# A change to a kernel

A Trainium2 kernel in raw Bass. Each change is traced through the code before it is run; then its result is given, and at the end why.

## The inputs

From the reference program:

~~~python
kernel_name = 'mk_seq_postln_d1_jaxref_r4_cb6094'
_drawn_inputs = setup_inputs
def setup_inputs(seed: int=0):
    np.random.seed(seed)
    _w = jnp.asarray
    def _L0_attn_setup():
        import jax, jax.numpy as jnp
        import numpy as np
        B, T, D = (4, 1024, 256)
        def _rmsnorm(y, w):
            return y * jax.lax.rsqrt(jnp.mean(y * y, axis=-1, keepdims=True) + 1e-06) * w
        key = jax.random.key(seed)
        ks = jax.random.split(key, 6)
        std = np.sqrt(2.0 / D).astype(np.float32)
        return {'x': jax.random.normal(ks[0], (B, T, D), dtype=jnp.float32), 'Wr': jax.random.normal(ks[1], (D, D), dtype=jnp.float32) * std, 'Wk': jax.random.normal(ks[2], (D, D), dtype=jnp.float32) * std, 'Wv': jax.random.normal(ks[3], (D, D), dtype=jnp.float32) * std, 'Wo': jax.random.normal(ks[4], (D, D), dtype=jnp.float32) * std, 'decay': jnp.ones((D,), dtype=jnp.float32) * 0.99, 'ln_w': jnp.ones((D,), dtype=jnp.float32)}
    _L0_attn_in = _L0_attn_setup()
    def _L0_ffn_setup():
        import jax, jax.numpy as jnp
        import numpy as np
        def _binarize(w):
            alpha = jax.lax.stop_gradient(jnp.mean(jnp.abs(w), axis=1, keepdims=True))
            bw = alpha * jnp.sign(w)
            return w + jax.lax.stop_gradient(bw - w)
        key = jax.random.key(seed)
        k1, k2, k3, k4, k5 = jax.random.split(key, 5)
        D, H = (256, 1024)
        x = jax.random.normal(k1, (64, 196, D), dtype=jnp.float32)
        w1 = jax.random.normal(k2, (H, D), dtype=jnp.float32) * 0.02
        b1 = jax.random.normal(k3, (H,), dtype=jnp.float32) * 0.02
        w2 = jax.random.normal(k4, (D, H), dtype=jnp.float32) * 0.02
        b2 = jax.random.normal(k5, (D,), dtype=jnp.float32) * 0.02
        return {'x': x, 'w1': w1, 'b1': b1, 'w2': w2, 'b2': b2}
    _L0_ffn_in = _L0_ffn_setup()
    _d = {'L0_attn_x': _L0_attn_in['x'], 'L0_attn_Wr': _L0_attn_in['Wr'], 'L0_attn_Wk': _L0_attn_in['Wk'], 'L0_attn_Wv': _L0_attn_in['Wv'], 'L0_attn_Wo': _L0_attn_in['Wo'], 'L0_attn_decay': _L0_attn_in['decay'], 'L0_attn_ln_w': _L0_attn_in['ln_w'], 'L0_ffn_w1': _L0_ffn_in['w1'], 'L0_ffn_b1': _L0_ffn_in['b1'], 'L0_ffn_w2': _L0_ffn_in['w2'], 'L0_ffn_b2': _L0_ffn_in['b2']}
    _x0 = _d['L0_attn_x']
    _d['L0_attn_x'] = jax.random.normal(jax.random.fold_in(jax.random.key(seed), 1), (8, 2048, 256), dtype=_x0.dtype)
    del _x0
    return _d
def setup_inputs(seed=0):
    import zlib
    import numpy as np
    out = dict(_drawn_inputs(seed))
    spreads = {'L0_attn_decay': (0.9900000095367432, 0.2), 'L0_attn_ln_w': (1.0, 0.2)}
    factors = {'L0_ffn_b1': 8.0, 'L0_ffn_b2': 2.923}
    for name, (base, spread) in spreads.items():
        noise = np.random.default_rng([zlib.crc32(name.encode()), seed]).standard_normal(out[name].shape)
        drawn = base * np.exp(spread * noise) if base else spread * noise
        out[name] = jnp.asarray(drawn.astype(out[name].dtype))
    for name, factor in factors.items():
        out[name] = (out[name] * factor).astype(out[name].dtype)
    return out
~~~

## The kernel

This version passes the check below. Parts that the changes do not touch are left out, as marked.

~~~python
import concourse.bass as bass
from concourse import mybir
from contextlib import ExitStack
P = 128
def postln_layer_kernel(nc, x, Wr, Wk, Wv, Wo, decay, ln_w, w1, b1, w2, b2, out):
    fp32, fp16, bf16 = mybir.dt.float32, mybir.dt.float16, mybir.dt.bfloat16
    ALU, ACT, AX = mybir.AluOpType, mybir.ActivationFunctionType, mybir.AxisListType
    B, T, D = x.shape
    H = w1.shape[0]
    CH = 512
    CPB = T // CH
    NCH = B * CPB
    TT = CH // P
    DC = D // P
    HC = H // P
    TOP = 16384.0
# ... lines 17 to 20 left out
    TINY = 1e-30
    EPS_RMS, EPS_LN = 1e-6, 1e-5
# ... lines 23 to 25 left out
    out_v = out.rearrange("b (c tt p) d -> (b c) p tt d", c=CPB, p=P)
    ctx = ExitStack()
    with ctx:
        def sb(name, shape, dt=fp32):
            return ctx.enter_context(nc.sbuf_tensor(name, shape, dt))
        def sem(name):
            return ctx.enter_context(nc.semaphore(name))
        ident = sb("ident", [P, P])
        ident16 = sb("ident16", [P, P], fp16)
        ones_col = sb("ones_col", [P, 1])
        ones_sq = sb("ones_sq", [P, P])
# ... lines 37 to 39 left out
        wo_hi = sb("wo_hi", [P, DC, D], fp16)
        wo_lo = sb("wo_lo", [P, DC, D], fp16)
        wo_inv = sb("wo_inv", [P, 1])
        w1T = sb("w1T", [P, DC, H], fp16)
# ... lines 44 to 50 stand in the diff
        w_inv = sb("w_inv", [P, 3])
        proj_in = sb("proj_in", [P, 3, DC, D])
        wo_in = sb("wo_in", [P, DC, D])
        w1_in = sb("w1_in", [P, HC, D])
# ... lines 55 to 64 left out
        alpha1 = sb("alpha1", [P, HC])
        alpha2 = sb("alpha2", [P, DC])
# ... lines 67 to 72 stand in the diff
        r_tanh = sb("r_tanh", [P, DC, CH])
        k_sb = sb("k_sb", [P, DC, CH])
        kvg = sb("kvg", [P, DC, CH])
        state = [sb(f"state{n}", [P, DC, CH]) for n in range(2)]
# ... lines 77 to 79 left out
        bounds = sb("bounds", [P, DC + 1])
# ... lines 81 to 93 left out
        res = [sb(f"res{n}", [P, TT, D]) for n in range(CPB)]
        x1_st = sb("x1_st", [P, 2, TT, D], fp16)
        x1_t = sb("x1_t", [P, 2, TT, DC, P], fp16)
        x1_hi, x1_lo = x1_t[:, 0], x1_t[:, 1]
# ... lines 98 to 104 stand in the diff
        z_rstd = sb("z_rstd", [P, TT])
        z_neg = sb("z_neg", [P, TT])
        z_shift = sb("z_shift", [P, TT])
        warm = sb("warm", [P, 1])
# ... lines 109 to 114 stand in the diff
        ps_f = ctx.enter_context(nc.psum_tensor("ps_f", [P, 2, CH], fp32))
        ps_r = ctx.enter_context(nc.psum_tensor("ps_r", [P, 3, CH], fp32))
        ps_s = ctx.enter_context(nc.psum_tensor("ps_s", [P, CH], fp32))
        f1_bank = [ps_f[:, 0, :], ps_f[:, 1, :], ps_r[:, 2, :]]
# ... lines 119 to 130 stand in the diff
        s_small_in, s_decay_in = sem("small_in_s"), sem("decay_in_s")
        s_zeroed, s_ident, s_const = sem("zeroed_s"), sem("ident_s"), sem("const_s")
        s_wmax, s_wsum = sem("wmax_s"), sem("wsum_s")
        s_setup_pe, s_setup_ev, s_setup_v, s_setup_a = (sem(n) for n in ("setup_pe", "setup_ev", "setup_v", "setup_a"))
        s_sgn, s_sgn2, s_wcopy, s_ready = sem("sgn_s"), sem("sgn2_s"), sem("wcopy_s"), sem("weights_ready_s")
        s_winv, s_wscl, s_proj_hi, s_alpha = sem("winv_s"), sem("wscl_s"), sem("proj_hi_s"), sem("alpha_s")
        s_clip = sem("clip_s")
# ... lines 138 to 144 stand in the diff
        s_scan, s_y, s_ysq, s_ysqs = sem("scan_s"), sem("y_s"), sem("ysq_s"), sem("ysqs_s")
        s_yq, s_yq2, s_yscl, s_yinv, s_yinv2, s_yh, s_yl = (sem(n) for n in (
            "yq_s", "yq2_s", "yscl_s", "yinv_s", "yinv2_s", "yh_s", "yl_s"))
        s_bounds, s_xbounds = sem("bounds_s"), sem("xbounds_s")
        s_sums, s_root = sem("sums_s"), sem("root_s")
        s_o, s_ms, s_rms, s_u = sem("o_s"), sem("ms_s"), sem("rms_s"), sem("u_s")
        s_ust, s_umv, s_uve, s_urstd = sem("ust_s"), sem("umv_s"), sem("uve_s"), sem("urstd_s")
        s_x1, s_t1, s_x1h, s_x1l, s_x1t = sem("x1_s"), sem("t1_s"), sem("x1h_s"), sem("x1l_s"), sem("x1t_s")
# ... lines 153 to 159 stand in the diff
        def stand_alone(eng):
            eng.sem_inc(s_passed[eng is nc.vector], 1)
# ... lines 162 to 170 left out
        def banks(t):
            return t.rearrange("p a (b d) -> p (a b) d", d=D)
        def tile_groups(left):
            n = HC // 2 if left > 2 else 1
# ... lines 175 to 181 stand in the diff
            def load(c, b, j):
                sp.dma_start(x_in[j][:, :, :], x_v[c]).then_inc(s_x_in[j], 16)
            for n in range(CPB):
                sp.sem_inc(s_stored[n], 16)
            sp.sem_inc(s_zout, TT)
            sp.sem_inc(s_xt, 16)
# ... lines 188 to 197 left out
            def transpose(dst, src):
                return sp.dma_start(dst[:, :, :, :, :].rearrange("p s tt dc t -> p (s tt dc) t"),
                                    src[:, :, :, :].rearrange("p s tt d -> p (s tt d)"), transpose=True)
            def step(i, b, j, left):
# ... lines 202 to 204 left out
                if left > 2:
                    sp.wait_ge(s_x1l, i + 2)
                    sp.wait_ge(s_f1, HC * i + HC)
                    sp.sem_inc(s_issued, 1)
                    transpose(x1_t, x1_st).then_inc(s_x1t, 16)
                if left > 3:
                    sp.wait_ge(s_xl, i + 4)
# ... lines 212 to 222 stand in the diff
                for tt in range(TT):
                    for dc in range(DC):
                        last = nc.tensor.transpose(banks(dst)[:, tt, dc * P:(dc + 1) * P],
                                                   src[:, tt, dc * P:(dc + 1) * P], ident[:, :])
# ... lines 227 to 233 left out
            def R(c, first, looped=True, ecs=range(DC), slot=0, ms=range(3)):
# ... lines 235 to 238 left out
                for ec in ecs:
                    for m in ms:
# ... lines 241 to 251 left out
                        for w, xx in ((proj_hi, x_split[slot][0]), (proj_hi, x_split[slot][1]),
                                      (proj_lo, x_split[slot][0])):
                            for dc in range(DC):
                                last = nc.tensor.matmul(ps_r[:, m, :], w[:, m, dc, ec * P:(ec + 1) * P],
                                                        xx[:, :, dc, :], start=(n == 0), stop=(n == 3 * DC - 1))
                                n += 1
                        last.then_inc(s_proj, 1)
            def O(c, k, last_chunk=False):
                dst = o_last if last_chunk else o_tok
                pe.wait_ge(s_ysqs, c + 1)
                for tt in range(TT):
                    last = nc.tensor.matmul(ps_s[:, tt:tt + 1], y_sqs[:, tt * P:(tt + 1) * P], ones_col[:, :],
                                            start=True, stop=True)
                last.then_inc(s_sums, 1)
# ... lines 266 to 272 stand in the diff
                    n = 0
                    for dc in range(DC):
                        for yy, w in ((y_hi, wo_hi), (y_hi, wo_lo), (y_lo, wo_hi)):
# ... lines 276 to 282 stand in the diff
                    pe.wait_ge(s_gelu, HC * c)
                transposes(ps_f[:, :, :], res[j], c).then_inc(s_t1, 1)
            def F1(c, left, tiles=range(HC), moved=False, gates=2):
                if moved:
                    pe.wait_ge(s_x1t, 16 * c + 16)
                pe.wait_ge(s_x1h, c + 1)
                pe.wait_ge(s_x1l, c + 1)
                for hc in tiles:
                    if hc == 0 and moved:
                        pe.wait_ge(s_gelu, HC * c)
                    if hc == NF - 1:
                        pe.wait_ge(s_r, DC * c + DC * min(left, gates))
                    if hc >= NF:
                        pe.wait_ge(s_gelu, HC * c + hc - NF + 1)
                    for dc in range(DC):
                        for n, xx in enumerate((x1_hi, x1_lo)):
                            last = nc.tensor.matmul(f1_bank[hc % NF], w1T[:, dc, hc * P:(hc + 1) * P],
                                                    xx[:, :, dc, :], start=(dc == 0 and n == 0),
# ... lines 301 to 307 stand in the diff
                pe.wait_ge(s_ysq, 2 * c + 2)
                if left > 3:
                    pe.wait_ge(s_xtmp, c + 2)
                nc.tensor.matmul(ps_bounds[:, 0:DC], ones_16[:, :], bounds_16[:, 0:DC], start=True,
                                 stop=True).then_inc(s_bounds, 1)
            def sum_wmax(dst, m, n, maxima):
# ... lines 314 to 343 stand in the diff
                    for ec in range(DC):
                        last = nc.tensor.transpose(proj_bank[n][:, dc * D + ec * P:dc * D + (ec + 1) * P],
                                                   proj_in[:, n, ec, dc * P:(dc + 1) * P], ident[:, :])
                last.then_inc(s_setup_pe, 1)
# ... lines 348 to 374 left out
            def prologue():
# ... lines 376 to 413 left out
                sum_wmax(ps_wmax[:, 5:6], 5, 1, 6)
                F1(0, NCH, range(NF))
# ... lines 416 to 436 stand in the diff
                    F1(i + 1, left - 1, range(2, 3), True)
# ... lines 438 to 448 stand in the diff
                    F1(i + 1, left - 1, range(2, HC))
            steps_of(pe, prologue, step)
        @block.scalar
        def _(act):
# ... lines 453 to 480 left out
            def x1h(c, nth):
                act.wait_ge(s_t1, nth)
                nc.scalar.activation(flat(x1_hi), banks(ps_f[:, :, :]), ACT.Copy, scale=X1S).then_inc(s_x1h, 1)
            def gelu(c, tiles=range(HC)):
                for hc in tiles:
                    act.wait_ge(s_f1, HC * c + hc + 1)
# ... lines 487 to 500 stand in the diff
                act.wait_ge(s_gelu, HC * c + part.stop)
                nc.scalar.activation(hid_hi[:, part, :], hid[:, part, :], ACT.Copy,
                                     scale=hid_scale[:, :]).then_inc(s_hh, part.stop - part.start)
            act.dma_start(dec_c[:, 0, :], decay.rearrange("(c p) -> p c", p=P),
                          allow_slow_non_contiguous=True).then_inc(s_decay_in, 16)
            act.dma_start(lnw_c[:, :], ln_w.rearrange("(c p) -> p c", p=P),
# ... lines 507 to 516 stand in the diff
            for n in range(3):
                act.wait_ge(s_setup_pe, n + 1)
                act.wait_ge(s_wscl, n + 1)
                nc.scalar.activation(proj_hi[:, n].rearrange("p c e -> p (c e)"), proj_bank[n], ACT.Copy,
                                     scale=w_scl[:, n:n + 1]).then_inc(s_proj_hi, 1)
            def clip_table(n):
                cols = slice(n * CH, (n + 1) * CH)
# ... lines 524 to 535 left out
            def alphas1():
                act.wait_ge(s_w1_in, 16)
                for hc in range(HC):
                    nc.scalar.activation(abs_w1[:, hc, :], w1_in[:, hc, :], ACT.Abs,
                                         accum_out=alpha1[:, hc:hc + 1]).then_inc(s_alpha, 1)
            def alphas2():
                act.wait_ge(s_w2_in, 16)
                for dc in range(DC):
                    nc.scalar.activation(abs_w2[:, dc, :], w2_in[:, dc, :], ACT.Abs,
                                         accum_out=alpha2[:, dc:dc + 1]).then_inc(s_alpha, 1)
            def w1_copies():
# ... lines 547 to 552 stand in the diff
                    dst = w2T[:, half * 4:half * 4 + 4, :].rearrange("p a d -> p (a d)")
                    nc.scalar.activation(dst, ps_o[:, half, :].bitcast(fp16), ACT.Copy).then_inc(s_wcopy, 1)
            def prologue():
# ... lines 556 to 561 stand in the diff
                clip_table(1)
                r_gates(0, 0, (1,))
                signs(w1_in, w1_sgn, s_w1_in, s_sgn)
                ysq(0)
                r_gates(1, 1, (0,))
# ... lines 567 to 572 stand in the diff
                ysq(1)
                xh(2, 2)
                alphas2()
                clip_table(2)
                yh(1)
# ... lines 578 to 594 stand in the diff
                if left > 3:
# ... lines 596 to 602 stand in the diff
                    gelu(i + 1, range(0, 3))
# ... lines 604 to 609 stand in the diff
                    if left > 2:
# ... lines 611 to 613 left out
                    for part in tile_groups(left - 1):
                        if part.start > 3 or left == 2:
                            gelu(i + 1, range(part.start, part.stop))
# ... lines 617 to 630 stand in the diff
                                               scalar=x_scl[:, j, 0:1], in1=flat(x_split[slot][0]), op0=ALU.mult,
# ... lines 632 to 638 stand in the diff
                nc.vector.tensor_reduce(y_q[:, 0:1], ps_bounds[:, 0:DC], AX.X, ALU.add).then_inc(s_yq, 1)
                dve.wait_ge(s_yq, c + 1)
                nc.vector.tensor_scalar(y_q[:, 1:2], y_q[:, 0:1], 1.0 / YTOP ** 2, TINY, ALU.mult,
                                        ALU.max).then_inc(s_yq2, 1)
# ... lines 643 to 668 left out
            def mean_sq(c):
                dve.wait_ge(s_sums, c + 1)
                nc.vector.tensor_scalar(ms[:, :], ps_s[:, 0:TT], 1.0 / D, 4.0 * EPS_RMS, ALU.mult,
# ... lines 672 to 679 stand in the diff
            def ustats(c):
                for tt in range(TT):
                    dve.wait_ge(s_u, TT * c + tt + 1)
                    nc.vector.bn_stats(u_st[:, tt, :], u[:, tt, :]).then_inc(s_ust, 1)
# ... lines 684 to 706 left out
            def hl(c, part, tail=None):
                if tail is None:
                    dve.wait_ge(s_hh, HC * c + (HC // 2 if part.stop <= HC // 2 else HC))
                elif part.start in POOL_TILES:
                    dve.wait_ge(s_hh_odd, len(POOL_TILES) * tail + POOL_TILES.index(part.start) + 1)
                else:
                    dve.wait_ge(s_hh, HC * (NCH - 2) + len(ACT_TILES) * tail + ACT_TILES.index(part.start) + 1)
# ... lines 714 to 728 stand in the diff
                    nc.vector.bn_aggr(z_mv[:, tt, :], z_st[:, tt, :]).then_inc(s_zmv, 1)
            chain = sem("dve_setup_chain")
# ... lines 731 to 735 left out
            def proj_scale(n):
                nc.vector.tensor_reduce(w_max[:, n:n + 1], proj_in[:, n], AX.XY, ALU.max,
                                        apply_absolute_value=True).then_inc(s_wmax, 1)
# ... lines 739 to 745 stand in the diff
            take_xbound(0, 0)
# ... lines 747 to 791 left out
            def hidden_scale():
                dve.wait_ge(s_wsum, 5)
                link(nc.vector.tensor_scalar_max(w_max[:, 5:6], ps_wmax[:, 5:6], TINY))
                link(nc.vector.reciprocal(w_scl[:, 5:6], w_max[:, 5:6]))
                nc.vector.tensor_scalar_mul(hid_scale[:, :], w_scl[:, 5:6], HTOP).then_inc(s_ready, 1)
# ... lines 797 to 803 stand in the diff
                kvs(0, 0, 0)
# ... lines 805 to 809 left out
                wo_split_lo()
# ... lines 811 to 817 stand in the diff
                mean_sq(0)
# ... lines 819 to 828 left out
                clip_min(3)
# ... lines 830 to 836 stand in the diff
                    residual1(i + 1, (j + 1) % CPB, o_tok if left > 2 else o_last)
                if left > 3:
                    take_xbound(i + 3, (j + 3) % CPB)
# ... lines 840 to 844 left out
                if left > 2:
                    kvs(i + 2, (j + 2) % CPB, 0)
# ... lines 847 to 856 stand in the diff
                elif left > 1:
                    for part in parts[2:5]:
                        hl(i, part, 0)
# ... lines 860 to 875 stand in the diff
            steps_of(dve, prologue, step)
        @block.gpsimd
# ... lines 878 to 887 stand in the diff
            def y_unscale(c):
                nc.gpsimd.tensor_tensor(y_inv[:, 0:1], y_q[:, 1:2], half_one[:, :], ALU.pow).then_inc(s_yinv, 1)
                pool.wait_ge(s_yinv, c + 1)
                nc.gpsimd.tensor_tensor(y_inv[:, 1:2], y_inv[:, 0:1], wo_inv[:, :], ALU.mult).then_inc(s_yinv2, 1)
            def ysqs(c):
                pool.wait_ge(s_ysq, 2 * c + 2)
                nc.gpsimd.tensor_tensor(y_sqs[:, :], y_sq[:, 0, :], y_sq[:, 1, :], ALU.add).then_inc(s_ysqs, 1)
# ... lines 895 to 911 left out
            def root_z(c):
                pool.wait_ge(s_zmv, TT * c + TT)
                pool.wait_ge(s_zout, TT * c + TT)
                stand_alone(pool)
                nc.gpsimd.tensor_scalar(z_ve[:, :], z_mv[:, :, 1], EPS_LN, 1.0, ALU.add, ALU.mult).then_inc(s_zve, 1)
                pool.wait_ge(s_zve, c + 1)
                nc.gpsimd.tensor_tensor(z_rstd[:, :], z_ve[:, :], neg_half[:, :], ALU.pow).then_inc(s_zrstd, 1)
                nc.gpsimd.tensor_scalar(z_neg[:, :], z_mv[:, :, 0], -1.0, 1.0, ALU.mult, ALU.mult).then_inc(s_zneg, 1)
# ... lines 920 to 925 stand in the diff
            nc.gpsimd.memset(ones_sq[:, :], 1.0)
            nc.gpsimd.memset(ones_16[:, :], 1.0)
            nc.gpsimd.memset(neg_half[:, :], -0.5)
            nc.gpsimd.memset(neg_one[:, :], -1.0)
# ... lines 930 to 950 left out
            def prologue():
# ... lines 952 to 962 left out
                y_scale(1)
# ... lines 964 to 986 stand in the diff
_OUTS = [((8, 2048, 256), 'float32')]
# ... lines 988 to 1005 left out
~~~

## The check

Each version is built for the chip and then run in the instruction-level simulator with its race detector on. The run must end, and the outputs must be finite and agree with the reference within bounds. A version can fail by a data race, a semaphore race, a deadlock, NaN or inf, wrong values, a read of memory that it has not written, or a refusal by the build. The simulator fills memory that was never written with NaN and refuses most reads of bytes that still belong to an earlier tile.

## Change 1, to the kernel above

~~~diff
--- before.py
+++ after.py
@@ -44,7 +44,10 @@
         w2T = sb("w2T", [P, HC, D], fp16)
         f1_scale = sb("f1_scale", [P, HC])
         b1c = sb("b1c", [P, HC])
-        b2c = sb("b2c", [P, DC])
+        b2_row = sb("b2_row", [P, TT, D])
+        alpha2_row = sb("alpha2_row", [P, TT // 2, D])
+        diag = sb("diag", [P, DC, P])
+        x_sq = sb("x_sq", [P, TT, D], bf16)
         hid_scale = sb("hid_scale", [P, 1])
         decay_f = sb("decay_f", [P, DC, CH])
         clip_g = sb("clip_g", [P, DC, T])
@@ -67,6 +70,7 @@
         hid_bound = sb("hid_bound", [P, 2, HC])
         x_in = [sb(f"x_in{n}", [P, TT, D]) for n in range(CPB)]
         x_scl = sb("x_scl", [P, CPB, 5])
+        x_root = sb("x_root", [P, 1])
         x_st = sb("x_st", [P, 2, TT, D], fp16)
         x_t = sb("x_t", [P, 2, TT, DC, P], fp16)
         x_hi, x_lo = x_t[:, 0], x_t[:, 1]
@@ -98,7 +102,6 @@
         hid = sb("hid", [P, HC, CH])
         hid_hi = sb("hid_hi", [P, HC, CH], fp16)
         hid_lo = sb("hid_lo", [P, HC, CH], fp16)
-        z_t = sb("z_t", [P, DC, CH])
         z_st = sb("z_st", [P, TT, 6])
         z_mv = sb("z_mv", [P, TT, 2])
         z_ve = sb("z_ve", [P, TT])
@@ -109,6 +112,7 @@
         neg_one = sb("neg_one", [P, 1])
         neg_half = sb("neg_half", [P, TT])
         half_one = sb("half_one", [P, 1])
+        z_t = w1_in[:, 0:TT, :]
         abs_w1 = hid[:, 0:HC // 2, :].rearrange("p a (b d) -> p (a b) d", d=D)
         abs_w2 = hid[:, HC // 2:HC, :].rearrange("p (c a) t -> p c (a t)", c=DC)
         ps_o = ctx.enter_context(nc.psum_tensor("ps_o", [P, 2, CH], fp32))
@@ -119,12 +123,14 @@
         NF = len(f1_bank)
         proj_bank = [ps_o[:, 0, :], ps_o[:, 1, :], ps_f[:, 0, :]]
         o_tok = ps_o[:, :, :].rearrange("p a (b d) -> p (a b) d", d=D)
+        z_bank = [t[:, n, 0:D] for t in (ps_o, ps_r) for n in range(2)]
         o_last = ps_r[:, 0:2, :].rearrange("p a (b d) -> p (a b) d", d=D)
         x_bank, x_split = [ps_r, ps_o], [(x_hi, x_lo), (x1_hi, x1_lo)]
         ps_bounds = ps_s[:, TT:TT + DC + 1]
         bounds_16 = bounds[:, :].bitcast(bf16)[:, 1::2]
         ps_wmax = ps_s[:, TT + DC + 1:TT + DC + 7]
         ps_womax = ps_f[:, 0, 0:2]
+        ps_arow = ps_s[:, CH - D:CH]
         w_max_16 = w_max[:, :].bitcast(bf16)[:, 1::2]
         s_proj_in = [sem(f"proj_in_s{n}") for n in range(3)]
         s_wo_in, s_w1_in, s_w2_in = (sem(n) for n in ("wo_in_s", "w1_in_s", "w2_in_s"))
@@ -138,7 +144,7 @@
         s_lnw, s_wo_hi = sem("lnw_s"), sem("wo_hi_s")
         s_passed = [sem("passed_pool_s"), sem("passed_dve_s")]
         s_x_in = [sem(f"x_in_s{n}") for n in range(CPB)]
-        s_xmax, s_xscl, s_xun = sem("xmax_s"), sem("xscl_s"), sem("xun_s")
+        s_xscl, s_xun = sem("xscl_s"), sem("xun_s")
         s_xtmp = sem("xtmp_s")
         s_tx, s_xh, s_xl, s_xt = sem("tx_s"), sem("xh_s"), sem("xl_s"), sem("xt_s")
         s_proj, s_r, s_kg, s_kvg = sem("proj_s"), sem("r_s"), sem("kg_s"), sem("kvg_s")
@@ -153,7 +159,9 @@
         s_hh_odd = sem("hh_odd_s")
         s_issued = sem("issued_s")
         s_f1, s_gelu, s_hh, s_hl = sem("f1_s"), sem("gelu_s"), sem("hh_s"), sem("hl_s")
-        s_f2, s_zt, s_t2, s_zadd = sem("f2_s"), sem("zt_s"), sem("t2_s"), sem("zadd_s")
+        s_f2, s_zmul, s_x1b, s_zadd = sem("f2_s"), sem("zmul_s"), sem("x1b_s"), sem("zadd_s")
+        s_diag, s_arow = sem("diag_s"), sem("arow_s")
+        s_xsq, s_xroot = sem("xsq_s"), sem("xroot_s")
         s_zst, s_zmv, s_zve, s_zrstd, s_zout = sem("zst_s"), sem("zmv_s"), sem("zve_s"), sem("zrstd_s"), sem("zout_s")
         s_zneg, s_zshift = sem("zneg_s"), sem("zshift_s")
         s_stored = [sem(f"stored_s{n}") for n in range(CPB)]
@@ -175,7 +183,7 @@
             return [slice(h, h + n) for h in range(0, HC, n)]
         POOL_TILES = [1, 3]
         ACT_TILES = [h for h in range(HC) if h not in POOL_TILES]
-        quarter = [slice(0, HC // 4), slice(HC // 4, HC // 2)]
+        pairs = [slice(h, h + 2) for h in range(0, HC, 2)]
         block = ctx.enter_context(nc.Block())
         @block.sync
         def _(sp):
@@ -212,11 +220,16 @@
                     sp.wait_ge(s_proj, 6 * i + 18)
                     sp.sem_inc(s_issued, 1)
                     transpose(x_t, x_st).then_inc(s_xt, 16)
-                sp.wait_ge(s_zout, TT * i + 2 * TT)
-                sp.dma_start(out_v[i], res[j][:, :, :]).then_inc(s_stored[j], 16)
+                if left > 1:
+                    sp.wait_ge(s_zout, TT * i + 2 * TT)
+                    sp.dma_start(out_v[i], res[j][:, :, :]).then_inc(s_stored[j], 16)
+                else:
+                    for half in (slice(0, 2), slice(2, TT)):
+                        sp.wait_ge(s_zout, TT * i + TT + half.stop)
+                        sp.dma_start(out_v[i][:, half], res[j][:, half, :]).then_inc(s_stored[j], 16)
             steps_of(sp, lambda: None, step)
             for n in range(CPB):
-                sp.wait_ge(s_stored[n], 16 + 16 * B)
+                sp.wait_ge(s_stored[n], 16 + 16 * B + (16 if n == CPB - 1 else 0))
         @block.tensor
         def _(pe):
             def transposes(dst, src, c):
@@ -266,7 +279,7 @@
                 pe.wait_ge(s_yh, c + 1)
                 pe.wait_ge(s_yl, c + 1)
                 if k >= 2 and not last_chunk:
-                    pe.wait_ge(s_zadd, c - 1)
+                    pe.wait_ge(s_zmul, 2 * c - 2)
                 elif k == 1:
                     pe.wait_ge(s_wcopy, 4)
                 for tt in range(TT):
@@ -276,7 +289,8 @@
                             last = nc.tensor.matmul(dst[:, tt, :], yy[:, dc, tt * P:(tt + 1) * P], w[:, dc, :],
                                                     start=(n == 0), stop=(n == 3 * DC - 1))
                             n += 1
-                last.then_inc(s_o, 1)
+                    if tt % 2:
+                        last.then_inc(s_o, 1)
             def T1(c, j, first):
                 pe.wait_ge(s_x1, TT * c + TT)
                 if not first:
@@ -301,7 +315,7 @@
                                                     stop=(dc == DC - 1 and n == 1))
                     last.then_inc(s_f1, 1)
             def sum_xbound(c):
-                pe.wait_ge(s_xmax, c + 1)
+                pe.wait_ge(s_xsq, c + 1)
                 nc.tensor.matmul(ps_bounds[:, DC:DC + 1], ones_16[:, :], bounds_16[:, DC:DC + 1], start=True,
                                  stop=True).then_inc(s_xbounds, 1)
             def sum_bounds(c, left):
@@ -314,30 +328,40 @@
                 pe.wait_ge(s_wmax, maxima)
                 nc.tensor.matmul(dst, ones_16[:, :], w_max_16[:, m:m + n], start=True,
                                  stop=True).then_inc(s_wsum, 1)
-            def F2(c, left, groups):
-                if groups[0].start == 0:
+            def F2(c, left, pieces):
+                if 0 in pieces[0][0] and pieces[0][1].start == 0:
                     if left > 2:
                         pe.wait_ge(s_u, TT * c + 2 * TT)
                     else:
-                        pe.wait_ge(s_zadd, c)
-                for tiles in groups:
-                    for dc in range(DC):
-                        for hc in tiles:
-                            if dc == 0:
-                                pe.wait_ge(s_hl, HC * c + hc + 1)
-                            for n, hh in enumerate((hid_hi, hid_lo)):
-                                last = nc.tensor.matmul(ps_o[:, dc, :], w2T[:, hc, dc * P:(dc + 1) * P],
-                                                        hh[:, hc, :], start=(hc == 0 and n == 0),
-                                                        stop=(hc == HC - 1 and n == 1))
+                        pe.wait_ge(s_zmul, 2 * c)
+                for tiles, hcs in pieces:
+                    for hc in hcs[::2]:
+                        if tiles[0] == 0:
+                            pe.wait_ge(s_hl, HC * c + hc + 2)
+                        for tt in tiles:
+                            for h in (hc, hc + 1):
+                                for n, hh in enumerate((hid_hi, hid_lo)):
+                                    last = nc.tensor.matmul(o_tok[:, tt, :], hh[:, h, tt * P:(tt + 1) * P],
+                                                            w2T[:, h, :], start=(h == 0 and n == 0),
+                                                            stop=(h == HC - 1 and n == 1))
+                    if tiles[-1] % 2:
+                        last.then_inc(s_f2, 1)
+            def F2_last(c):
+                pe.wait_ge(s_zmul, 2 * c)
+                for hc in range(HC):
+                    pe.wait_ge(s_hl, HC * c + hc + 1)
+                    for tt in range(TT):
+                        for n, hh in enumerate((hid_hi, hid_lo)):
+                            last = nc.tensor.matmul(z_bank[tt], hh[:, hc, tt * P:(tt + 1) * P], w2T[:, hc, :],
+                                                    start=(hc == 0 and n == 0), stop=(hc == HC - 1 and n == 1))
                         if hc == HC - 1:
                             last.then_inc(s_f2, 1)
-            def T2(c):
-                pe.wait_ge(s_zt, DC * c + DC)
-                for tt in range(TT):
-                    for dc in range(DC):
-                        last = nc.tensor.transpose(o_tok[:, tt, dc * P:(dc + 1) * P],
-                                                   z_t[:, dc, tt * P:(tt + 1) * P], ident[:, :])
-                last.then_inc(s_t2, 1)
+            def alpha2_to_row():
+                pe.wait_ge(s_diag, 1)
+                for dc in range(DC):
+                    last = nc.tensor.matmul(ps_arow[:, dc * P:(dc + 1) * P], ones_sq[:, :], diag[:, dc, :],
+                                            start=True, stop=True)
+                last.then_inc(s_arow, 1)
             def proj_transposes(n):
                 pe.wait_ge(s_proj_in[n], 16)
                 for dc in range(DC):
@@ -416,21 +440,23 @@
                 pe.wait_ge(s_ready, 2)
                 sum_xbound(3)
                 F1(0, NCH, range(NF, HC))
+                pe.wait_ge(s_xtmp, 4)
+                alpha2_to_row()
                 pe.wait_ge(s_gelu, 6)
                 R(2, False, looped=False, ecs=(0,), ms=(2,))
                 R(2, False, looped=False, ecs=(1,))
             def step(i, b, j, left):
-                if left > 2:
-                    F2(i, left, (range(0, HC // 2), range(HC // 2, HC)))
+                odd = [((1,), range(0, HC)), ((3,), range(0, HC))]
+                if left > 2:
+                    F2(i, left, [((0, 2), range(0, HC))] + odd)
+                elif left > 1:
+                    F2(i, left, [((0, 2), range(0, 2))])
+                    T1(i + 1, (j + 1) % CPB, False)
+                    F2(i, left, [((0, 2), range(2, HC))] + odd)
                 else:
-                    F2(i, left, (range(0, 1), range(1, 2)))
-                if left == 2:
-                    T1(i + 1, (j + 1) % CPB, False)
-                if left < 3:
-                    F2(i, left, [range(h, h + 2) for h in range(2, HC, 2)])
+                    F2_last(i)
                 if left > 1:
                     F1(i + 1, left - 1, range(0, 2), left > 2)
-                T2(i)
                 if left > 2:
                     pe.wait_ge(s_ms, i + 2)
                     sum_bounds(i + 2, left)
@@ -438,11 +464,10 @@
                     mid = HC - 2 if left > 3 else HC // 2 + 1
                     F1(i + 1, left - 1, range(3, mid), True)
                     O(i + 2, 2, last_chunk=left == 3)
-                    F1(i + 1, left - 1, range(mid, HC - 1), True)
+                    F1(i + 1, left - 1, range(mid, HC), True)
                     if left > 4:
                         pe.wait_ge(s_ms, i + 3)
                         sum_xbound(i + 4)
-                    F1(i + 1, left - 1, range(HC - 1, HC), True)
                     if left > 3:
                         R(i + 3, False)
                 elif left > 1:
@@ -487,14 +512,17 @@
                     nc.scalar.activation(hid[:, hc, :], f1_bank[hc % NF], ACT.Gelu,
                                          bias=b1c[:, hc:hc + 1],
                                          scale=f1_scale[:, hc:hc + 1]).then_inc(s_gelu, 1)
-            def zt(c):
-                for dc in range(DC):
-                    act.wait_ge(s_f2, DC * c + dc + 1)
-                    nc.scalar.activation(z_t[:, dc, :], ps_o[:, dc, :], ACT.Identity, bias=b2c[:, dc:dc + 1],
-                                         scale=alpha2[:, dc:dc + 1]).then_inc(s_zt, 1)
-            def norm2(c, j):
+            def xsq(c, b, j, first=False):
+                act.wait_ge(s_x_in[j], 16 * b + 16)
+                if not first:
+                    act.wait_ge(s_xbounds, c)
+                nc.scalar.activation(x_sq[:, :, :], x_in[j][:, :, :], ACT.Square,
+                                     accum_out=bounds[:, DC:DC + 1]).then_inc(s_xsq, 1)
+            def norm2(c, j, last=False):
                 act.wait_ge(s_zshift, c + 1)
                 for tt in range(TT):
+                    if last and tt == 2:
+                        act.wait_ge(s_zshift, c + 2)
                     nc.scalar.activation(res[j][:, tt, :], res[j][:, tt, :], ACT.Identity,
                                          bias=z_shift[:, tt:tt + 1], scale=z_rstd[:, tt:tt + 1]).then_inc(s_zout, 1)
             def hh(c, part):
@@ -507,10 +535,11 @@
                           allow_slow_non_contiguous=True).then_inc(s_small_in, 16)
             act.dma_start(b1c[:, :], b1.rearrange("(c p) -> p c", p=P),
                           allow_slow_non_contiguous=True).then_inc(s_small_in, 16)
-            act.dma_start(b2c[:, :], b2.rearrange("(c p) -> p c", p=P),
-                          allow_slow_non_contiguous=True).then_inc(s_small_in, 16)
+            act.dma_start(b2_row[:, :, :], b2.rearrange("(o n d) -> o n d", o=1, n=1).to_broadcast(
+                [P, TT, D])).then_inc(s_small_in, 16)
             act.wait_ge(s_decay_in, 16)
             nc.scalar.activation(dec_c[:, 1, :], dec_c[:, 0, :], ACT.Sigmoid).then_inc(s_setup_a, 1)
+            xsq(0, 0, 0, first=True)
             act.wait_ge(s_setup_v, 1)
             nc.scalar.activation(dec_c[:, 2, :], dec_c[:, 1, :], ACT.Ln).then_inc(s_setup_a, 1)
             xh(0, 0)
@@ -547,6 +576,10 @@
                 act.wait_ge(s_setup_pe, 5)
                 for dc in range(DC):
                     nc.scalar.activation(w1T[:, dc, :], ps_f[:, dc, :].bitcast(fp16), ACT.Copy).then_inc(s_wcopy, 1)
+            def take_alpha2_row():
+                act.wait_ge(s_arow, 1)
+                for n in range(TT // 2):
+                    nc.scalar.activation(alpha2_row[:, n, :], ps_arow, ACT.Copy)
             def w2_copies():
                 act.wait_ge(s_setup_pe, 6)
                 for half in range(2):
@@ -556,6 +589,7 @@
                 act.wait_ge(s_setup_a, 2)
                 act.wait_ge(s_const, 1)
                 clip_table(0)
+                xsq(1, 0, 1)
                 r_gates(0, 0, (0,))
                 wo_split_hi()
                 xh(1, 1, slot=1)
@@ -567,6 +601,7 @@
                 yh(0)
                 w1_copies()
                 r_gates(1, 1, (1,))
+                xsq(2, 0, 2)
                 alphas1()
                 signs(w2_in, w2_sgn, s_w2_in, s_sgn2)
                 act.wait_ge(s_ysqs, 1)
@@ -578,17 +613,18 @@
                 clip_table(3)
                 w2_copies()
                 x1h(0, 1)
+                xsq(3, 0, 3)
                 nc.scalar.activation(warm[:, :], ones_col[:, :], ACT.Gelu)
                 act.wait_ge(s_ready, 1)
                 gelu(0)
+                take_alpha2_row()
                 act.wait_ge(s_ready, 2)
                 hh(0, tile_groups(NCH)[0])
-                act.wait_ge(s_alpha, HC + DC + 1)
             def step(i, b, j, left):
                 if left > 2:
                     r_gates(i + 2, (j + 2) % CPB, (0,))
+                    hh(i, tile_groups(left)[1])
                     x1h_rows(i + 1, (j + 1) % CPB)
-                    hh(i, tile_groups(left)[1])
                     r_gates(i + 2, (j + 2) % CPB, (1,))
                 elif left > 1:
                     x1h(i + 1, 2)
@@ -596,7 +632,6 @@
                     xh_rows(i + 3, (j + 3) % CPB)
                 if left > 2:
                     ysq(i + 2, (0,))
-                zt(i)
                 if left > 2:
                     ysq(i + 2, (1,))
                 if left > 3:
@@ -604,6 +639,8 @@
                     yh(i + 2)
                     gelu(i + 1, range(3, HC - 2))
                     hh(i + 1, tile_groups(left - 1)[0])
+                    if left > 4:
+                        xsq(i + 4, b + 1, j)
                     gelu(i + 1, range(HC - 2, HC))
                     norm2(i, j)
                 elif left > 1:
@@ -617,14 +654,10 @@
                         if part.start in ACT_TILES:
                             hh(i + 1, part)
                 if left < 4:
-                    norm2(i, j)
+                    norm2(i, j, left == 1)
             steps_of(act, prologue, step)
         @block.vector
         def _(dve):
-            def xmax(c, b, j):
-                dve.wait_ge(s_x_in[j], 16 * b + 16)
-                nc.vector.tensor_reduce(bounds[:, DC:DC + 1], x_in[j][:, :, :], AX.XY, ALU.max,
-                                        apply_absolute_value=True).then_inc(s_xmax, 1)
             def xl(c, j, slot=0):
                 dve.wait_ge(s_xh, c + 1)
                 nc.vector.scalar_tensor_tensor(out=flat(x_split[slot][1]), in0=banks(x_bank[slot][:, 0:DC, :]),
@@ -632,7 +665,7 @@
                                                op1=ALU.subtract).then_inc(s_xl, 1)
             def take_xbound(c, j):
                 dve.wait_ge(s_xbounds, c + 1)
-                nc.vector.tensor_scalar(x_scl[:, j, 1:2], ps_bounds[:, DC:DC + 1], TINY, 1.0 / TOP, ALU.max,
+                nc.vector.tensor_scalar(x_scl[:, j, 1:2], ps_bounds[:, DC:DC + 1], TINY, 1.0 / TOP ** 2, ALU.max,
                                         ALU.mult).then_inc(s_xtmp, 1)
             def take_bounds(c):
                 dve.wait_ge(s_bounds, c + 1)
@@ -672,8 +705,9 @@
                                         ALU.add).then_inc(s_ms, 1)
             def residual1(c, j, src=o_tok):
                 dve.wait_ge(s_rms, c + 1)
-                dve.wait_ge(s_o, c + 1)
                 for tt in range(TT):
+                    if tt % 2 == 0:
+                        dve.wait_ge(s_o, 2 * c + tt // 2 + 1)
                     nc.vector.scalar_tensor_tensor(out=u[:, tt, :], in0=src[:, tt, :], scalar=rms[:, tt:tt + 1],
                                                    in1=x_in[j][:, tt, :], op0=ALU.mult,
                                                    op1=ALU.add).then_inc(s_u, 1)
@@ -714,15 +748,39 @@
                 nc.vector.scalar_tensor_tensor(out=hid_lo[:, part, :], in0=hid[:, part, :], scalar=hid_scale[:, :],
                                                in1=hid_hi[:, part, :], op0=ALU.mult,
                                                op1=ALU.subtract).then_inc(s_hl, part.stop - part.start)
+            def zmul(c):
+                for half in range(2):
+                    dve.wait_ge(s_f2, 2 * c + half + 1)
+                    nc.vector.tensor_tensor(z_t[:, 2 * half:2 * half + 2, :], o_tok[:, 2 * half:2 * half + 2, :],
+                                            alpha2_row[:, :, :], ALU.mult).then_inc(s_zmul, 1)
             def zadd(c, j):
-                dve.wait_ge(s_t2, c + 1)
-                nc.vector.tensor_tensor(res[j][:, :, :], o_tok[:, :, :], res[j][:, :, :], ALU.add).then_inc(s_zadd, 1)
-            def zstats(c, j, between=None):
+                dve.wait_ge(s_zmul, 2 * c + 2)
+                dve.wait_ge(s_x1b, 16 * c + 16)
+                nc.vector.tensor_tensor(res[j][:, :, :], z_t[:, :, :], res[j][:, :, :], ALU.add).then_inc(s_zadd, 1)
+            def diagonal():
+                dve.wait_ge(s_alpha, HC + DC + 1)
+                for dc in range(DC):
+                    last = nc.vector.tensor_scalar(diag[:, dc, :], ident[:, :], alpha2[:, dc:dc + 1], None, ALU.mult)
+                last.then_inc(s_diag, 1)
+            def z_last(c, j):
+                dve.wait_ge(s_x1b, 16 * c + 16)
+                dve.wait_ge(s_zneg, c)
+                for tt in range(TT):
+                    dve.wait_ge(s_f2, 2 * c + tt + 1)
+                    nc.vector.tensor_tensor(z_t[:, tt, :], z_bank[tt], alpha2_row[:, 0, :], ALU.mult).then_inc(s_zmul, 1)
+                    dve.wait_ge(s_zmul, 2 * c + tt + 1)
+                    nc.vector.tensor_tensor(res[j][:, tt, :], z_t[:, tt, :], res[j][:, tt, :], ALU.add).then_inc(s_zadd, 1)
+                    dve.wait_ge(s_zadd, c + tt + 1)
+                    nc.vector.bn_stats(z_st[:, tt, :], res[j][:, tt, :]).then_inc(s_zst, 1)
+                    if tt % 2:
+                        dve.wait_ge(s_zst, TT * c + tt + 1)
+                        stand_alone(dve)
+                        for t in (tt - 1, tt):
+                            nc.vector.bn_aggr(z_mv[:, t, :], z_st[:, t, :]).then_inc(s_zmv, 1)
+            def zstats(c, j):
                 dve.wait_ge(s_zadd, c + 1)
                 for tt in range(TT):
                     nc.vector.bn_stats(z_st[:, tt, :], res[j][:, tt, :]).then_inc(s_zst, 1)
-                if between is not None:
-                    mean_sq(between)
                 dve.wait_ge(s_zst, TT * c + TT)
                 stand_alone(dve)
                 for tt in range(TT):
@@ -739,7 +797,6 @@
                 dve.wait_ge(s_wsum, n + 1)
                 link(nc.vector.tensor_scalar(w_inv[:, n:n + 1], ps_wmax[:, n:n + 1], TINY, 1.0 / TOP, ALU.max, ALU.mult))
                 nc.vector.reciprocal(w_scl[:, n:n + 1], w_inv[:, n:n + 1]).then_inc(s_wscl, 1)
-            xmax(0, 0, 0)
             dve.wait_ge(s_decay_in, 16)
             dve.wait_ge(s_setup_a, 1)
             nc.vector.tensor_scalar_max(dec_c[:, 1, :], dec_c[:, 1, :], CLIP_DEC).then_inc(s_setup_v, 1)
@@ -797,7 +854,6 @@
                 nc.vector.tensor_scalar(alpha2[:, :], alpha2[:, :], w_max[:, 5:6], 1.0 / (H * HTOP), ALU.mult,
                                         ALU.mult).then_inc(s_alpha, 1)
             def prologue():
-                xmax(1, 0, 1)
                 wo_maxima()
                 take_xbound(1, 1)
                 dve.wait_ge(s_clip, DC)
@@ -811,7 +867,6 @@
                 take_bounds(0)
                 dve.wait_ge(s_clip, 2 * DC)
                 kvs(1, 1, 0)
-                xmax(2, 0, 2)
                 yl(0)
                 scans(1, 1, 0)
                 kvs(1, 1, 1)
@@ -830,7 +885,7 @@
                 x1l(0)
                 mean_sq(1)
                 hidden_scale()
-                xmax(3, 0, 3)
+                diagonal()
             def step(i, b, j, left):
                 parts = tile_groups(left)
                 if left > 1:
@@ -847,10 +902,9 @@
                 if left > 1:
                     norm1(i + 1, b + (j + 1) // CPB, (j + 1) % CPB)
                 if left > 2:
-                    for part in quarter:
+                    for part in pairs:
                         hl(i, part)
                     x1l_rows(i + 1, (j + 1) % CPB)
-                    hl(i, parts[1])
                     scans(i + 2, (j + 2) % CPB, 0)
                     kvs(i + 2, (j + 2) % CPB, 1)
                     scans(i + 2, (j + 2) % CPB, 1)
@@ -860,16 +914,20 @@
                     x1l(i + 1)
                     for part in parts[5:]:
                         hl(i, part, 0)
+                if left > 1:
+                    zmul(i)
+                if left > 2:
+                    take_bounds(i + 2)
                 if left > 3:
                     xl_rows(i + 3, (j + 3) % CPB)
                 if left > 2:
-                    take_bounds(i + 2)
-                zadd(i, j)
-                if left > 2:
                     yl(i + 2)
-                zstats(i, j, i + 2 if left > 2 else None)
-                if left > 4:
-                    xmax(i + 4, b + 1, j)
+                    mean_sq(i + 2)
+                if left > 1:
+                    zadd(i, j)
+                    zstats(i, j)
+                else:
+                    z_last(i, j)
                 if left == 2:
                     for part in tile_groups(left - 1):
                         hl(i + 1, part, 1)
@@ -878,10 +936,21 @@
         def _(pool):
             def scales(c, j):
                 pool.wait_ge(s_xtmp, c + 1)
-                nc.gpsimd.tensor_tensor(x_scl[:, j, 0:1], x_scl[:, j, 1:2], neg_one[:, :], ALU.pow).then_inc(s_xscl, 1)
+                nc.gpsimd.tensor_tensor(x_scl[:, j, 0:1], x_scl[:, j, 1:2], neg_half[:, 0:1], ALU.pow).then_inc(s_xscl, 1)
             def unscales(c, j):
+                pool.wait_ge(s_xscl, c + 1)
+                nc.gpsimd.tensor_tensor(x_root[:, :], x_scl[:, j, 0:1], x_scl[:, j, 1:2], ALU.mult).then_inc(s_xroot, 1)
+                pool.wait_ge(s_xroot, c + 1)
                 nc.gpsimd.tensor_tensor(x_scl[:, j, 2:5], w_inv[:, :],
-                                        x_scl[:, j, 1:2].to_broadcast([P, 3]), ALU.mult).then_inc(s_xun, 1)
+                                        x_root[:, :].to_broadcast([P, 3]), ALU.mult).then_inc(s_xun, 1)
+            def x1b(c, j, moved, first=False):
+                if moved:
+                    pool.wait_ge(s_x1t, 16 * c + 16)
+                if not first:
+                    pool.wait_ge(s_x1b, 16 * c)
+                pool.wait_ge(s_x1l, c + 1)
+                pool.sem_inc(s_issued, 1)
+                pool.dma_start(res[j][:, :, :], b2_row[:, :, :], accum_op=ALU.add).then_inc(s_x1b, 16)
             def y_scale(c):
                 pool.wait_ge(s_yq2, c + 1)
                 nc.gpsimd.tensor_tensor(y_scl[:, :], y_q[:, 1:2], neg_half[:, 0:1], ALU.pow).then_inc(s_yscl, 1)
@@ -920,6 +989,21 @@
                 pool.wait_ge(s_zrstd, c + 1)
                 pool.wait_ge(s_zneg, c + 1)
                 nc.gpsimd.tensor_tensor(z_shift[:, :], z_neg[:, :], z_rstd[:, :], ALU.mult).then_inc(s_zshift, 1)
+            def root_z_half(c, half):
+                cols = slice(2 * half, 2 * half + 2)
+                pool.wait_ge(s_zmv, TT * c + 2 * half + 2)
+                pool.wait_ge(s_zout, TT * c + TT)
+                stand_alone(pool)
+                nc.gpsimd.tensor_scalar(z_ve[:, cols], z_mv[:, cols, 1], EPS_LN, 1.0, ALU.add,
+                                        ALU.mult).then_inc(s_zve, 1)
+                pool.wait_ge(s_zve, c + half + 1)
+                nc.gpsimd.tensor_tensor(z_rstd[:, cols], z_ve[:, cols], neg_half[:, cols], ALU.pow).then_inc(s_zrstd, 1)
+                nc.gpsimd.tensor_scalar(z_neg[:, cols], z_mv[:, cols, 0], -1.0, 1.0, ALU.mult,
+                                        ALU.mult).then_inc(s_zneg, 1)
+                pool.wait_ge(s_zrstd, c + half + 1)
+                pool.wait_ge(s_zneg, c + half + 1)
+                nc.gpsimd.tensor_tensor(z_shift[:, cols], z_neg[:, cols], z_rstd[:, cols],
+                                        ALU.mult).then_inc(s_zshift, 1)
             nc.gpsimd.memset(ident[:, :], 0.0).then_inc(s_zeroed, 1)
             nc.gpsimd.memset(ident16[:, :], 0.0).then_inc(s_zeroed, 1)
             nc.gpsimd.memset(ones_col[:, :], 1.0)
@@ -964,23 +1048,28 @@
                 y_unscale(1)
                 ysqs(1)
                 root_rms(1)
+                x1b(0, 0, False, True)
             def step(i, b, j, left):
                 if left > 3:
                     scales(i + 3, (j + 3) % CPB)
                     unscales(i + 3, (j + 3) % CPB)
                 if left > 1:
                     root_u(i + 1)
-                if left > 2:
+                    x1b(i + 1, (j + 1) % CPB, left > 2)
+                if left > 2:
+                    ysqs(i + 2)
                     y_scale(i + 2)
                     y_unscale(i + 2)
-                if left > 2:
-                    ysqs(i + 2)
                 if left > 2:
                     root_rms(i + 2)
                 if left in (2, 3):
                     for h in POOL_TILES:
                         hh_odd(i + 1, slice(h, h + 1))
-                root_z(i)
+                if left > 1:
+                    root_z(i)
+                else:
+                    for half in range(2):
+                        root_z_half(i, half)
             steps_of(pool, prologue, step)
 _INS = ['L0_attn_x', 'L0_attn_Wr', 'L0_attn_Wk', 'L0_attn_Wv', 'L0_attn_Wo', 'L0_attn_decay', 'L0_attn_ln_w',
         'L0_ffn_w1', 'L0_ffn_b1', 'L0_ffn_w2', 'L0_ffn_b2']
~~~

### Trace

1. Hunks in order.
   - Buffers: `b2c` becomes `b2_row` (4 KiB); `alpha2_row`, `diag`, `x_sq` and `x_root` are added; `z_t` becomes a view of `w1_in`.
   - PSUM views `z_bank` and `ps_arow` are added, the latter in bank `ps_s`.
   - `s_xmax`, `s_zt` and `s_t2` go; `s_xsq`, `s_xroot`, `s_zmul`, `s_x1b`, `s_diag` and `s_arow` come.
   - SP: the last store is split in two.
   - PE: `O` increments `s_o` twice per chunk; `F2` is token-major; `F2_last` and `alpha2_to_row` are new; `T2` goes; `F1` calls are merged.
   - ACT: `xsq`, `take_alpha2_row` and halved `norm2` are added; `zt` goes; `hh` moves before `x1h_rows`.
   - DVE: `zmul`, `diagonal` and `z_last` are added; `pairs` replaces `quarter`; `take_bounds` and `mean_sq` move.
   - Pool: square-root scales, the accumulating DMA `x1b` and `root_z_half` are added; `ysqs(i + 2)` moves ahead of `y_scale(i + 2)`.

2. Space: growth is 4+2+1+2 KiB less the 4 KiB of `z_t`, about 5 KiB per partition. The full total is not printed. `z_t` over `w1_in` is first written by `zmul(0)`, after `F2(0)`. That needs hidden values computed from w1T, so the sign and absolute-value reads of `w1_in` in the ACT prologue are behind it.

3. Does the new x bound keep the values right? `bounds[:, DC]` holds the sum of squares per partition, and the ones matmul sums it over partitions. The scale is (S/TOP²)^-0.5 = TOP/√S. `x_root` = q^-0.5·q = √q, its inverse. For 131072 normal values √S is about 362, so scaled values stay in the hundreds, within fp16. `xsq(c)` waits `s_xbounds >= c` and `sum_xbound(c)` waits `s_xsq >= c+1`: no overwrite and no early read.

4. Do the `F2` groups destroy each other? `o_tok` tiles 0 and 1 share bank 0, tiles 2 and 3 bank 1. Tiles 0 and 2 interleave in different banks; tile 1 starts after tile 0 has ended. The Trainium skill's "PSUM — Partial Sum Buffer" says that a starting matmul clears bits, not data, so finished tile 0 survives. `s_f2` rises after tile 1 and after tile 3, matching `2 * c + half + 1`. In `F2_last` each of the four tiles has a bank of its own.

5. Counts at c=31: `s_f2` stands at 62, and `z_last` waits 63 to 66. `s_zmul` waits 62 before `F2_last`. `s_zshift` reaches 32, then 33, as `norm2` waits. SP waits `s_zout` 4·31+4+2=130, then 132. `s_stored[3]` ends at 16+128+16=160, the final wait. `s_o` reaches 2c+2 and is awaited per pair. All agree.

6. Can `x1b` add b2 before the x1 readers finish? It waits `s_x1l >= c+1`, behind x1h, and where moved also `s_x1t`. `zadd` waits `s_x1b` 16c+16. Earlier DMAs are closed by the wait at 16c. The wait that covers the load of `b2_row` is in left-out lines.

7. `alpha2_to_row` sits in the PE prologue behind `s_xtmp >= 4`, met by `take_xbound(3)` in DVE step 0. That needs `sum_xbound(3)`, issued earlier on PE, and `residual1(1)`, whose `O(1)` belongs to the prologue. `s_diag` is raised before DVE step 0. No cycle shows. `alpha2_row` carries no increment, but ACT's following `hh(0)` does, and ACT is strict FIFO; DVE meets it through `s_hh`.

8. Bank `ps_s` now. It holds the sums (columns 0 to 3), the bounds (4 to 6), `ps_wmax` (7 to 12) and `ps_arow`. In step i, PE issues `sum_bounds(i+2)`, F1 tile 2, F1 tiles 3 up to `mid`, then `O(i+2)`. `O` begins with `pe.wait_ge(s_ysqs, c + 1)` and writes `ps_s[:, tt:tt + 1]`; its waits on `s_yh`, `s_yl` and `s_zmul` come after those sums. DVE's `take_bounds(i+2)` reads `ps_bounds[:, 0:DC]` of the same bank after `s_bounds`. What orders that read before the write?

9. In the old code Pool ran `y_scale(i+2)`, which waits `s_yq2 >= c+1` and so follows the `take_bounds` reduction, and only then `ysqs(i+2)`. Thus `s_ysqs` implied that the DVE read had ended. Now `ysqs(i+2)` comes first and waits only `s_ysq >= 2c+2`, from ACT. Take i=0: c=2, `s_ysq` = 6 lets Pool raise `s_ysqs` to 3 while DVE may still be in `zmul(0)`, ahead of `take_bounds(2)`.

10. Does another path close it? The Pool waits before it are `s_xtmp` (take_xbound(i+3), early in the step), Pool's own `s_xscl` and `s_xroot`, those of `root_u(i+1)` for the earlier chunk, and in `x1b(i+1)` `s_x1t`, `s_x1b` for the earlier DMA and `s_x1l` for i+1: none needs `take_bounds(i+2)`. The PE waits between are `s_x1t`, `s_x1h`, `s_x1l`, `s_r`, and `s_gelu` for at most tiles 0 to 2 of chunk i+1. ACT issues those gelus before `yh(i+2)`, so they do not carry y_scale's dependency. `s_ms >= i+2` is mean_sq(i+1). None is raised after `take_bounds(i+2)`.

11. Columns 0 to 3 and 4 to 5 do not overlap in bytes, yet the skill's PSUM page requires guarding by bank × quadrant, with disjoint columns still colliding. The kernel's other guards on this bank, `s_ms` before `sum_bounds` and `s_xtmp` inside it, follow that rule. In time, F1 tiles 2 to 5 stand between `sum_bounds` and the sums, about 16 matmuls of 512 columns, so actual overlap is not certain; the missing order is.

12. Does moving `ysqs` also expose `y_sqs` to `O(i+1)`? `root_u(i+1)` in the same Pool step depends on u, hence on rms, mean_sq and the sums of chunk i+1. That read is over.

13. Weighing: counts, values, accumulation and the new prologue waits close on the printed lines. The one open pair is the PE sums of `O(i+2)` against the DVE bounds reduction in bank `ps_s`, from step 0 up to left == 3. A detector working on ordering should report it at the first steady step; only one judging by actual time overlap would let it by. The forecast is a PSUM bank race.

Verdict before the run: it fails with a data race (chance of passing: 27 in 100).

### Result

The version failed with a data race.

~~~text
PsumBankConflict: PSUM bank conflict (core 0): PE WRITE(ps_s) and the earlier DVE READ(ps_s) both use PSUM bank 7, partitions 0-31, and nothing orders them: the earlier instruction is DVE instruction #115 and engine PE is only synchronized with DVE instructions through #112.
Prior Instruction I-3134 : DVE TensorReduce wait:S[bounds_s]>=R[DVE_tmp_3057] out=[dt.float32@y_q_set:[[2, 128], [1, 1]]] in=[dt.float32@ps_s_set+4:[[512, 128], [1, 2]]] op=AluOpType.add axis=AxisListType.X  update:S[yq_s]++1
Current Instruction I-807 :  PE Matmult wait:S[ysqs_s]>=R[PE_tmp_804] out=[dt.float32@ps_s_set:[[512, 128], [1, 1]]] in=[dt.float32@ones_col_set:[[1, 128], [1, 1]], dt.float32@y_sqs_set:[[512, 128], [1, 128]]] start_tensor_calc=True stop_tensor_calc=True tile_size=(128, 128) tile_position=(0, 0) 
~~~

## Trying a fix

Steps 8 to 10 found this. The PE write is the `O(i+2)` sums matmul, waiting `s_ysqs`; the DVE read, #115, is the `take_bounds` reduction raising `s_yq`. PE knows DVE only through #112. A PE wait on `s_yq` supplies the order and keeps `ysqs` early.

~~~diff
--- before.py
+++ after.py
@@ -273,4 +273,5 @@
                 dst = o_last if last_chunk else o_tok
                 pe.wait_ge(s_ysqs, c + 1)
+                pe.wait_ge(s_yq, c + 1)
                 for tt in range(TT):
                     last = nc.tensor.matmul(ps_s[:, tt:tt + 1], y_sqs[:, tt * P:(tt + 1) * P], ones_col[:, :],
~~~

`s_yq` rises once per chunk, when the bounds reduction has ended, so PE cannot write the sums before that read. DVE itself waits for each count before it can raise the next, so the wait is not ambiguous. No new cycle shows: `O` already needs `s_yl`, which `yl` raises later in the DVE step. The remaining risk is a later fault that the first steady step hid, above all in the last chunks or left-out lines. Chance of passing: 80 in 100.

The patched version passed the check.

The run confirms that this wait supplies the missing order and that no further fault stops the check; the patched version was not run on a chip. It cures the fault and keeps the whole change. The sums can no longer start ahead of the bounds reduction, the one overlap given up. Putting `ysqs(i + 2)` back behind `y_scale(i + 2)` on Pool is another place to mend, and would undo that line.

## Why change 1 failed

The rule that decides is in the Trainium skill's "PSUM — Partial Sum Buffer": accesses of two engines must be kept apart by bank and quadrant, even where their columns differ. Before the change, `y_scale(i + 2)` with its wait on `s_yq2` stood ahead of `ysqs(i + 2)` on Pool.

On a chip the missing order allows a PE write and a DVE read at once, which the skill says raises `PSUM_COLLISION` and can return wrong data. Several F1 matmuls lie between, so an overlap is possible, not certain.

The trace in hindsight. Steps 8 to 10 decided it: they name the pair, the implication lost when `ysqs(i + 2)` moved, and the absence of another edge.

Step 11's "about 16 matmuls of 512 columns" holds at left > 3, the first steady step included: `F1` issues DC × 2 = 4 matmuls per tile, and the tiles between are 2, then 3 to 5 (`mid` = HC - 2 = 6). It does not hold at left == 3, where `mid` is HC // 2 + 1 = 5, so tiles 2 to 4 give 12. At left == 3 the ACT lines that place the first gelus of chunk i+1 and `yh(i + 2)` are also left out, so for that step the missing edge of steps 10 and 13 is not shown by the printed code; the steps with left > 3 do not rest on those lines.

Step 6 left the wait that covers the load of `b2_row` to left-out lines, and step 2 formed no space total. The patched version leaves both as they were and passes, which settles them for the check. Step 7's finding of no cycle in the prologue is settled likewise.

To carry over. When a producer on one engine is moved ahead of a neighbour, list what its semaphore used to imply about other engines, and check every access that relied on it, in PSUM by bank and quadrant, disjoint columns included.
